# A change to a kernel

A Trainium2 kernel in raw Bass. Each change is traced through the code before it is run; then its result is given, and at the end why.

## The inputs

The reference program's inputs, by name, type and shape:

~~~text
x: float32 [32, 128, 128]
cond_1024: float32 [32, 128]
L0_cond_Wx: float32 [128, 128]
L0_cond_Wh: float32 [128, 128]
L0_cond_b: float32 [128]
L1_cond_w_q: float32 [128, 128]
L1_cond_b_q: float32 [128]
L1_cond_w_k: float32 [128, 128]
L1_cond_b_k: float32 [128]
L1_cond_w_v: float32 [128, 128]
L1_cond_b_v: float32 [128]
L1_cond_w_o: float32 [128, 128]
L1_cond_b_o: float32 [128]
L1_cond_w_f1: float32 [128, 512]
L1_cond_b_f1: float32 [512]
L1_cond_w_f2: float32 [512, 128]
L1_cond_b_f2: float32 [128]
L1_cond_w_ada: float32 [128, 768]
L1_cond_b_ada: float32 [768]
~~~

## The kernel

This version passes the check below. Parts that the changes do not touch are left out, as marked.

~~~python
import math
import numpy as np
import concourse.bass as bass
from concourse import mybir
from contextlib import ExitStack
F32 = mybir.dt.float32
F16 = mybir.dt.float16
I32 = mybir.dt.int32
ALU = mybir.AluOpType
ACT = mybir.ActivationFunctionType
AX = mybir.AxisListType
N, T, D = 32, 128, 128
H, HD = 16, 8
FF = 512
P = 128
TS = P // N
TILES = 4
STEPS = TS * TILES
GROUPS = T // STEPS
GW = TILES * D
PAIRW = 2 * TILES
NT = GROUPS * TILES
NH3 = 3 * H
VW = HD + 1
QBUFS = 4
# ... lines 26 to 35 left out
def nn(value):
    return max(value, 0) if isinstance(value, int) else value
class Chain:
    def __init__(self, eng, sem):
        self.eng, self.sem, self.base, self.n, self.per = eng, sem, 0, 0, None
    def start(self, step, per=None, behind=0):
        if per is None and isinstance(step, int) and step == 0:
            return
        if self.per is None:
            self.per = per or self.n
        self.base, self.n = self.per * step, behind
    def add(self, ins):
        self.n += 1
        ins.then_inc(self.sem, 1)
    def sync(self):
        self.eng.wait_ge(self.sem, self.base + self.n)
    def link(self, ins):
        self.add(ins)
        self.sync()
# ... lines 55 to 71 left out
def build(nc, x, cond, Wx, Wh, b, w_q, b_q, w_k, b_k, w_v, b_v, w_o, b_o, w_f1, b_f1, w_f2, b_f2, w_ada, b_ada, out):
# ... lines 73 to 75 left out
    with ctx:
        def sb(name, shape, dt=F32):
            return ctx.enter_context(nc.sbuf_tensor(name, shape, dt))
        def sem(name):
            return ctx.enter_context(nc.semaphore(name))
        def tiles(ap):
            return ap.rearrange("p (k d) -> p k d", k=TILES)
# ... lines 83 to 91 left out
        cond4 = sb("cond4", [P, TS, N])
        ident = sb("ident", [P, P])
        ident16 = sb("ident16", [P, P], F16)
        mask = sb("mask", [P, ROWG])
        ada = sb("ada", [P, 6 * D])
# ... lines 97 to 100 left out
        X1 = sb("X1", [P, GROUPS * GW])
        X2 = sb("X2", [P, GROUPS * GW])
        XN = [sb(f"XN{i}", [P, NT]) for i in range(2)]
        QK = sb("QK", [P, N, 8, T], F16)
        U1 = X2
# ... lines 106 to 108 left out
        LA, LB = sb("LA", [P, NT]), sb("LB", [P, NT])
# ... lines 110 to 113 left out
        xT_sb = sb("xT_sb", [P, GW])
        hsT = sb("hsT", [P, STEPS * N])
# ... lines 116 to 119 left out
        U0 = [sb(f"U0{i}", [P, TILES, D]) for i in range(2)]
        SQU = [sb(f"SQU{i}", [P, TILES, D]) for i in range(2)]
        UP = [sb(f"UP{i}", [P, TILES, D]) for i in range(2)]
        uT = [sb(f"uT{i}", [P, GW]) for i in range(2)]
# ... lines 124 to 133 left out
        QD = [Tq[i][:, :, :, :].rearrange("p a k d -> p (a k d)").bitcast(F16)[:, 0:4 * ROWG * T]
# ... lines 135 to 148 left out
        GA = place(GROUPS * GW)
        U3 = place(GROUPS * GW)
        o_ld = [place(2 * GW) for _ in range(2)]
        oT = [place(GW) for _ in range(2)]
        PA = [tiles(place(GW)) for _ in range(2)]
        SQ3 = [place(3 * GW).rearrange("p (a k d) -> p a k d", a=3, k=TILES) for _ in range(2)]
        spare = [Pb[i][:, :, :, :].rearrange("p j g q -> p (j g q)") for i in range(2)]
        vb, vsq, vT = ([spare[i][:, n * FF:(n + 1) * FF] for i in range(2)] for n in range(3))
        ssv = sb("ssv", [P, 2, TILES])
        RV = sb("RV", [P, 6, TILES])
        ps = ctx.enter_context(nc.psum_tensor("ps", [P, 8, 512], F32))
        rnn_w = sem("rnn_w")
        all_w = sem("all_w")
        x_in = [sem(f"x_in{i}") for i in range(2)]
        x_copied = sem("x_copied")
        pool_const = sem("pool_const")
        pool_chain = sem("pool_chain")
        condT_ps = sem("condT_ps")
        cond_ready = sem("cond_ready")
        ada_ps = sem("ada_ps")
        ada_used = sem("ada_used")
        setup_done = sem("setup_done")
        xT_ps = sem("xT_ps")
        xT_copied = sem("xT_copied")
        xw_ready = sem("xw_ready")
        h_ready = sem("h_ready")
        rnn_mm = sem("rnn_mm")
# ... lines 176 to 181 stand in the diff
        ru_ready = sem("ru_ready")
        ln_ready = sem("ln_ready")
        ru_ready3 = sem("ru_ready3")
        rv_max = sem("rv_max")
        rv_sqrt = sem("rv_sqrt")
        up_ready = sem("up_ready")
        uT_ps = sem("uT_ps")
        uT_copied = sem("uT_copied")
        qkv_ps = sem("qkv_ps")
        t_done = sem("t_done")
        sqt_done = sem("sqt_done")
        hs_ready = sem("hs_ready")
        hr_ready = sem("hr_ready")
        f_ready = sem("f_ready")
        q1_done = sem("q1_done")
        q2_done = sem("q2_done")
        v_ready = sem("v_ready")
        v_out = sem("v_out")
        d_ps = sem("d_ps")
        d_copied = sem("d_copied")
        s_ps = sem("s_ps")
        p_ready = sem("p_ready")
        pv_ps = sem("pv_ps")
        ot_copied = sem("ot_copied")
# ... lines 206 to 227 left out
        um_done3 = sem("um_done3")
        ln_ready3 = sem("ln_ready3")
        u_stored3 = sem("u_stored3")
        squ_done3 = sem("squ_done3")
        uss_done3 = sem("uss_done3")
        up_ready3 = sem("up_ready3")
        uT_ps3 = sem("uT_ps3")
        uT_copied3 = sem("uT_copied3")
        f1_ps = sem("f1_ps")
        v_done = sem("v_done")
        vsq_done = sem("vsq_done")
        vT_ps = sem("vT_ps")
        vT_copied = sem("vT_copied")
        f2_ps = sem("f2_ps")
        p2_done = sem("p2_done")
        ga2_ready = sem("ga2_ready")
        sqp2_ready = sem("sqp2_ready")
        sqg2_ready = sem("sqg2_ready")
        xg2_ready = sem("xg2_ready")
        r32_done = sem("r32_done")
        ab2_ready = sem("ab2_ready")
        tmp2_ready = sem("tmp2_ready")
        y_done = sem("y_done")
# ... lines 251 to 256 stand in the diff
        chain_pool = sem("chain_pool")
        chain_bn3 = sem("chain_bn3")
        chain_small3 = sem("chain_small3")
        chain_rv = sem("chain_rv")
        x1x2_done = sem("x1x2_done")
        qk_in = [sem(f"qk_in{i}") for i in range(QBUFS)]
        v_in, o_out = ([sem(f"{n}{i}") for i in range(2)] for n in ("v_in", "o_out"))
        o_in = [sem(f"o_in{i}") for i in range(2)]
        y_out = sem("y_out")
        hr_sqrt, low_done = sem("hr_sqrt"), sem("low_done")
        block = ctx.enter_context(nc.Block())
        def dram_pair(ap, i, s):
            v = ap.rearrange("n (i k s) d -> s n i k d", i=GROUPS // 2, s=TS)
            return v[s, :, bass.ds(i, 1), :, :].rearrange("n o k d -> n (o k) d")
        def pair_rows(store, i, s):
            return store[s * N:(s + 1) * N, bass.ds(i * 2 * GW, 2 * GW)].rearrange("n (k d) -> n k d", d=D)
        dram_tile = lambda ap, j, s: ap.rearrange("n (g k s) d -> s n g k d", g=GROUPS, s=TS)[s, :, bass.ds(j, 1), :, :].rearrange("n o k d -> n (o k) d")
        def rows4(ap, width=D):
            return ap.unsqueeze(1).broadcast_to([P, TILES, width])
        def cols(store, j, width):
            return store[:, bass.ds(j * width, width)]
        def per_tile(numbers, j):
            return cols(numbers, j, TILES).unsqueeze(2).broadcast_to([P, TILES, D])
# ... lines 280 to 282 left out
        def _(sp):
            def load_x(j, par):
                for s in range(TS):
                    sp.dma_start(tiles(cols(X1, j, GW))[s * N:(s + 1) * N, :, :], dram_tile(x, j, s)).then_inc(x_in[par], 16)
# ... lines 287 to 293 left out
            for dst, bias in ((ada, b_ada), (bo, b_o), (b1, b_f1), (b2, b_f2), (bqkv[:, 0:D], b_q), (bqkv[:, D:2 * D], b_k), (bqkv[:, 2 * D:3 * D], b_v)):
# ... lines 295 to 304 left out
            def store_v(j, par):
                sp.wait_ge(v_ready, j + 1)
                for s in range(TS):
# ... lines 308 to 324 left out
            def batch(i, u):
                n, par = QBUFS * i + u, u % 2
                last = isinstance(i, int) and i == N // QBUFS - 1
                if not last:
                    sp.wait_ge(s_ps, 2 * n + 2)
                    load_qk(n + QBUFS, u)
                if not (isinstance(n, int) and (n == 0 or n == N - 1)):
                    sp.wait_ge(pv_ps, n)
                    load_v(n + 1, 1 - par)
                if not (isinstance(n, int) and n < 3):
# ... lines 335 to 340 left out
            def load_o(i, par):
                sp.wait_ge(oT_ps, nn(2 * i - 2))
                for s in range(TS):
# ... lines 344 to 346 left out
            def store_y(i):
                sp.wait_ge(y_done, 2 * i + 2)
                for s in range(TS):
                    sp.dma_start(dram_pair(out, i, s), pair_rows(X2, i, s)).then_inc(y_out, 16)
            with sp.Fori(0, GROUPS // 2) as i:
                store_y(i)
            sp.wait_ge(y_out, 16 * TS * (GROUPS // 2))
        @block.gpsimd
        def _(pool):
            G = nc.gpsimd
            G.memset(ident[:, :], 0.0).then_inc(pool_chain, 1)
            G.memset(ones_row[:, :], 1.0).then_inc(pool_const, 1)
            G.memset(Vaug[:, :, :, :], 1.0).then_inc(pool_const, 1)
            G.memset(ones[:, :], 1.0).then_inc(pool_chain, 1)
            for i in range(2):
                G.memset(Vb[i][:, :], 0.0).then_inc(pool_const, 1)
            pool.wait_ge(pool_chain, 2)
            G.affine_select(out=ident[:, :], in_=ident[:, :], compare_op=ALU.not_equal, fill=1.0, base=0,
                            pattern=[[-1, P]], channel_multiplier=1).then_inc(pool_chain, 1)
            pool.wait_ge(pool_chain, 3)
            G.tensor_copy(ident16[:, :], ident[:, :]).then_inc(pool_const, 1)
            def copy_x(j, par, loads):
                pool.wait_ge(x_in[par], 64 * loads)
                pool.wait_ge(xT_ps, nn(j - 1))
                G.tensor_tensor(x_st[par][:, :, :], tiles(cols(X1, j, GW)), ones[:, :].unsqueeze(2).broadcast_to([P, TILES, D]),
                                ALU.mult).then_inc(x_copied, 1)
# ... lines 373 to 398 stand in the diff
                pool.wait_ge(uT_ps, nn(j - 1))
                G.tensor_tensor(UP[par][:, :, :], tiles(cols(U1, j, GW)), per_tile(RU, j), ALU.mult).then_inc(up_ready, 1)
            def scale_v(j, par):
                pool.wait_ge(hr_ready, j + 1)
                pool.wait_ge(v_out, 64 * j)
                f = HS[:, 2 * TILES * H:NH].unsqueeze(2).broadcast_to([P, TILES * H, HD])
                G.tensor_tensor(Vaug[:, :, :, 0:HD].rearrange("p k h d -> p (k h) d"), heads(par, 2), f, ALU.mult).then_inc(v_ready, 1)
            def low_parts(j, par):
                pool.wait_ge(q1_done, 2 * j + 2)
                for i in range(2):
                    G.tensor_tensor(QK12[par][i][:, :, 1 + i, :], heads(par, i), QK12[par][i][:, :, 0, :], ALU.subtract).then_inc(low_done, 1)
            def project(j, par, pair=None):
                scale_v(j, par)
                if pair is not None:
                    clip_u(j + 2, par, pair)
                low_parts(j, par)
# ... lines 415 to 421 stand in the diff
                for u in range(2):
                    project(2 * i + u, u, i + 1)
            project(GROUPS - 2, 0)
            project(GROUPS - 1, 1)
            def gated(j, par):
                pool.wait_ge(p_done, j + 1)
                G.tensor_tensor(tiles(cols(GA, j, GW)), PA[par][:, :, :], rows4(ada[:, 2 * D:3 * D]), ALU.mult).then_inc(ga_ready, 1)
                pool.wait_ge(ga_ready, j + 1)
                pool.wait_ge(r3_done, nn(j - 1))
                G.tensor_tensor(SQ3[par][:, 2, :, :], tiles(cols(GA, j, GW)), tiles(cols(X1, j, GW)), ALU.mult).then_inc(xg_ready, 1)
            by_pairs(pool, gated)
            pool.wait_ge(ab_ready, 1)
            def update(j, done):
                G.tensor_tensor(tiles(cols(GA, j, GW)), tiles(cols(GA, j, GW)), per_tile(BE, j), ALU.mult).then_inc(done, 1)
            by_pairs(pool, lambda j, par: update(j, tmp_ready))
            def modulate3(j, par):
                pool.wait_ge(u0_done3, j + 1)
                G.tensor_tensor(tiles(cols(U3, j, GW)), tiles(cols(U3, j, GW)), rows4(ada[:, 4 * D:5 * D]), ALU.mult).then_inc(um_done3, 1)
            by_pairs(pool, modulate3)
            def gated2(j, par):
                pool.wait_ge(p2_done, j + 1)
                G.tensor_tensor(tiles(cols(GA, j, GW)), PA[par][:, :, :], rows4(ada[:, 5 * D:6 * D]), ALU.mult).then_inc(ga2_ready, 1)
                pool.wait_ge(ga2_ready, j + 1)
                pool.wait_ge(r32_done, nn(j - 1))
                G.tensor_tensor(SQ3[par][:, 2, :, :], tiles(cols(GA, j, GW)), tiles(cols(X2, j, GW)), ALU.mult).then_inc(xg2_ready, 1)
            def clip_u3(j, par):
                pool.wait_ge(uT_ps3, nn(j - 1))
                G.tensor_tensor(UP[par][:, :, :], tiles(cols(U3, j, GW)), per_tile(RU, j), ALU.mult).then_inc(up_ready3, 1)
# ... lines 450 to 465 left out
        def _(act):
            A = nc.scalar
            def group(i, par):
                for s in range(STEPS):
                    act.wait_ge(rnn_mm, STEPS * i + s + 1)
                    A.activation(hsT[:, s * N:(s + 1) * N], ps[:, par, s * N:(s + 1) * N], ACT.Tanh).then_inc(h_ready, 1)
            by_pairs(act, group)
            def square_u(j, par, store, stored, summed, squared):
                act.wait_ge(stored, j + 1)
                act.wait_ge(summed, nn(j - 1))
                A.activation(SQU[par][:, :, :], tiles(cols(store, j, GW)), ACT.Square).then_inc(squared, 1)
            for u in range(2):
                square_u(GROUPS - 2 + u, u, U1, u_stored, uss_done, squ_done)
            def copy_uT(j, par, bank, done, readers, count, copied):
                act.wait_ge(done, j + 1)
                act.wait_ge(readers, nn(count))
                A.activation(uT[par][:, :], ps[:, bank, :], ACT.Copy).then_inc(copied, 1)
            def copy_d(j, k):
                act.wait_ge(d_ps, TILES * j + k + 1)
                src = ps[:, 6 + k % 2, :].bitcast(F16).rearrange("p (g s n) -> p g s n", g=8, s=TS)
                dst = QK[:, :, :, bass.ds(STEPS * j + TS * k, TS)].rearrange("p n g s -> p g s n")
                A.activation(dst, src, ACT.Copy).then_inc(d_copied, 1)
            def project(j, par, last=False):
# ... lines 489 to 493 left out
                if not last:
                    copy_uT(j + 1, 1 - par, 1 - par, uT_ps, qkv_ps, TILES * j, uT_copied)
                lag, lag2 = (not (isinstance(j, int) and j < n) for n in (1, 2))
# ... lines 497 to 505 left out
                act.wait_ge(d_ps, nn(TILES * (j - 1)))
# ... lines 507 to 515 left out
            project(GROUPS - 1, 1, last=True)
# ... lines 517 to 520 left out
            def exps(n, par):
                for hf in range(2):
                    act.wait_ge(s_ps, 2 * n + hf + 1)
                    act.wait_ge(pv_ps, nn(n - 1))
                    A.activation(Pb[par][:, 2 * hf:2 * hf + 2, :, :].rearrange("p j g q -> p (j g q)"),
                                 ps[:, 2 * hf:2 * hf + 2, :].rearrange("p j c -> p (j c)"),
# ... lines 527 to 532 left out
            def squares(j, par, p_sem, sqp, ga_sem, sqg, summed):
                act.wait_ge(p_sem, j + 1)
                act.wait_ge(summed, nn(j - 1))
                A.activation(SQ3[par][:, 0, :, :], PA[par][:, :, :], ACT.Square).then_inc(sqp, 1)
                act.wait_ge(ga_sem, j + 1)
                A.activation(SQ3[par][:, 1, :, :], tiles(cols(GA, j, GW)), ACT.Square).then_inc(sqg, 1)
            def after_attention(j, par):
                act.wait_ge(oT_ps, j + 1)
                act.wait_ge(wo_ps, nn(j - 1))
                A.activation(oT[par][:, :], ps[:, 3 * par, :], ACT.Copy).then_inc(oT_copied, 1)
                if not (isinstance(j, int) and j == 0):
# ... lines 544 to 550 left out
            def scaled(j, dst, src, numbers, done):
                for k in range(TILES):
                    at = bass.ds(j * GW + k * D, D)
                    ins = A.activation(dst[:, at], src[:, at], ACT.Copy, scale=numbers[:, bass.ds(TILES * j + k, 1)])
                ins.then_inc(done, 1)
            act.wait_ge(ab_ready, 1)
            by_pairs(act, lambda j, par: scaled(j, X2, X1, AL, ax_ready))
            act.wait_ge(ln_ready3, 1)
            by_pairs(act, lambda j, par: scaled(j, U3, X2, LA, xs_done3))
# ... lines 560 to 563 left out
            def copy_vT(j, k):
                act.wait_ge(vT_ps, TILES * j + k + 1)
                act.wait_ge(f2_ps, nn(TILES * j + k - 1))
                A.activation(vT[k % 2], ps[:, 5, :], ACT.Copy).then_inc(vT_copied, 1)
# ... lines 568 to 570 left out
            def hidden(j, par, last=False):
                lag = not (isinstance(j, int) and j == 0)
# ... lines 573 to 576 left out
                if not last:
# ... lines 578 to 583 left out
                if not last:
# ... lines 585 to 595 left out
            hidden(GROUPS - 1, 1, last=True)
# ... lines 597 to 602 left out
        def _(dve):
            V = nc.vector
            small = Chain(dve, chain_small)
# ... lines 606 to 609 left out
            V.tensor_copy(h0T[:, :], ps[:, 2, 0:N]).then_inc(h_ready, 1)
            V.tensor_copy(cond4[:, :, :], ps[:, 2, 0:N].unsqueeze(1).broadcast_to([P, TS, N])).then_inc(cond_ready, 1)
            def copy_xT(j):
                dve.wait_ge(xT_ps, j + 1)
                dve.wait_ge(xw_ready, j)
                V.tensor_copy(xT_sb[:, :], ps[:, 4, :]).then_inc(xT_copied, 1)
            def add_ada():
                all_rows = {0: 5, 1: 6}
                dve.wait_ge(all_w, 14 * 16)
                for half, bank in all_rows.items():
                    c = 3 * D * half
                    dve.wait_ge(ada_ps, half + 1)
                    V.tensor_tensor(ada[:, c:c + 3 * D], ada[:, c:c + 3 * D], ps[:, bank, 0:3 * D], ALU.add).then_inc(ada_used, 1)
                dve.wait_ge(ada_used, 2)
                for c in (D, 4 * D):
                    V.tensor_scalar_add(ada[:, c:c + D], ada[:, c:c + D], 1.0).then_inc(ada_used, 1)
                dve.wait_ge(ada_used, 4)
                V.memset(carry[:, :], 0.0).then_inc(setup_done, 1)
            def statistics(store, j, par, chain):
                for k in range(TILES):
                    chain.add(V.bn_stats(st[par][:, k, :], store[:, bass.ds(j * GW + k * D, D)]))
            def combine(par, chain):
                chain.sync()
                V.memset(carry[:, 1:2], 0.0)
                for k in range(TILES):
# ... lines 635 to 645 stand in the diff
                combine(0, bn)
                bn.sync()
                keep(j, bn)
            bn = Chain(dve, chain_bn)
            def rsqrt(dst, src, xh, w, chain):
                chain.add(V.tensor_scalar(xh, src, -0.5, None, ALU.mult))
                chain.link(V.tensor_scalar(dst.bitcast(I32), src.bitcast(I32), -0.5, 1597463007.0, ALU.mult, ALU.add))
                for _ in range(3):
                    chain.link(V.tensor_tensor(w, dst, dst, ALU.mult))
                    chain.link(V.tensor_tensor(w, w, xh, ALU.mult))
                    chain.link(V.scalar_tensor_tensor(dst, w, 1.5, dst, ALU.add, ALU.mult))
            def ln_coefficients(at, w, xn, chain, ready):
                link, add = chain.link, chain.add
                mean, var = MV[:, at, 0], MV[:, at, 1]
                def row(i):
                    return S[:, i, 0:w]
                link(V.tensor_tensor(row(6), mean, mean, ALU.mult))
                link(V.tensor_tensor(row(7), row(6), var, ALU.add))
                add(V.tensor_scalar(xn[:, at], row(7), float(D), None, ALU.mult))
                link(V.tensor_scalar(row(0), row(7), float(D), EPS2, ALU.mult, ALU.max))
                rsqrt(row(9), row(0), row(6), row(7), chain)
                link(V.tensor_tensor(row(1), row(0), row(9), ALU.mult))
                link(V.tensor_scalar(row(8), row(1), EPS, MAXT, ALU.max, ALU.min))
                z = row(8)
# ... lines 670 to 675 left out
                link(V.tensor_scalar(SI[:, 1, 0:w], yi, 0x7FFFFF, 0x3F800000, ALU.bitwise_and, ALU.bitwise_or))
                m = SI[:, 1, 0:w].bitcast(F32)
                add(V.tensor_scalar(row(13), SI[:, 0, 0:w], -127.0, None, ALU.add))
                link(V.tensor_scalar(row(6), m, 1.0, None, ALU.add))
                link(V.reciprocal(row(7), row(6)))
                link(V.scalar_tensor_tensor(row(6), m, -1.0, row(7), ALU.add, ALU.mult))
                link(V.tensor_tensor(row(7), row(6), z, ALU.subtract))
                link(V.tensor_tensor(row(6), row(7), row(12), ALU.mult))
                link(V.tensor_tensor(row(10), row(6), z, ALU.add))
                z_or_m = row(10)
                link(V.tensor_tensor(row(11), z_or_m, z_or_m, ALU.mult))
                w2 = row(11)
                link(V.tensor_scalar(row(6), w2, 1.0 / 15, None, ALU.mult))
                src, to = 6, 7
                for k in (13, 11, 9, 7, 5, 3):
                    link(V.scalar_tensor_tensor(row(to), row(src), 1.0 / k, w2, ALU.add, ALU.mult))
                    src, to = to, src
                link(V.scalar_tensor_tensor(row(to), row(src), 1.0, z_or_m, ALU.add, ALU.mult))
                src, to = to, src
                link(V.scalar_tensor_tensor(row(to), row(13), 0.5 * math.log(2.0), row(src), ALU.mult, ALU.add))
                link(V.tensor_tensor(row(12), row(to), row(9), ALU.mult))
                link(V.tensor_tensor(row(6), row(12), row(12), ALU.mult))
                link(V.tensor_tensor(row(7), row(6), var, ALU.mult))
                link(V.tensor_scalar(row(14), row(7), LN_EPS, None, ALU.add))
# ... lines 700 to 710 stand in the diff
            def clip_factors(at, w, chain, ready):
                row = lambda i: S[:, i, 0:w]
                chain.link(V.tensor_scalar(row(16), USS[:, at], EPS2, None, ALU.max))
                rsqrt(row(17), row(16), row(18), row(19), chain)
                V.tensor_scalar(RU[:, at], row(17), CLIP, 1.0, ALU.mult, ALU.min).then_inc(ready, 1)
            def row(i):
                return S[:, i, :]
            ln1, clip1, front1 = Chain(dve, chain_ln), Chain(dve, chain_clip), Chain(dve, chain_front)
            def clip_pair(i):
                for u in range(2):
                    sum_u(2 * i + u, u, squ_done, uss_done)
# ... lines 722 to 753 stand in the diff
                q, k = QK12[par]
                V.tensor_copy(q[:, :, 2:4, :].rearrange("p h b d -> p h (b d)"), q[:, :, 0:2, :].rearrange("p h b d -> p h (b d)"))
                V.tensor_copy(k[:, :, 1, :], k[:, :, 0, :])
                V.tensor_copy(k[:, :, 3, :], k[:, :, 2, :]).then_inc(q2_done, 1)
            hd = Chain(dve, chain_heads)
            def project(j, par):
                hd.start(j)
                for k in range(TILES):
                    dve.wait_ge(qkv_ps, TILES * j + k + 1)
                    if k == 0:
                        dve.wait_ge(v_ready, nn(j - 1))
                        dve.wait_ge(low_done, nn(2 * (j - 1)))
                    V.tensor_tensor(Tq[par][:, :, k, :], ps[:, 2 + k, 0:3 * D].rearrange("p (a d) -> p a d", a=3),
                                    bqkv[:, :].rearrange("p (a d) -> p a d", a=3), ALU.add).then_inc(t_done, 1)
                dve.wait_ge(sqt_done, TILES * (j + 1))
                dve.wait_ge(v_ready, j)
                hs, tot = HS[:, 0:NH], HS[:, NH:]
                hd.link(V.reduce_sum(hs, SQT[:, :, :, :].rearrange("p a k (h d) -> p (a k h) d", d=HD), AX.X))
                hd.link(V.reduce_sum(tot, hs.rearrange("p (a h) -> p a h", h=H), AX.X))
                V.tensor_scalar(HS[:, :], HS[:, :], EPS2, None, ALU.max).then_inc(hs_ready, 1)
                if not (isinstance(j, int) and j == 0):
                    repeat_parts(j - 1, 1 - par)
                dve.wait_ge(hr_sqrt, j + 1)
# ... lines 777 to 794 left out
            def mask_q(n, buf, loads):
                par = buf % 2
                dve.wait_ge(qk_in[buf], 16 * loads)
                dve.wait_ge(s_ps, nn(2 * n - 2))
                for g in range(ROWG):
                    ins = V.tensor_scalar(QD[par][:, :, g, :], QKb[buf][:, 0:4, :], mask[:, g:g + 1], None, ALU.mult)
                ins.then_inc(qd_ready, 1)
            def evacuate(n, par):
                dve.wait_ge(pv_ps, n + 1)
                V.tensor_copy(OTs[par][:, :, :], ps[:, 4 + 3 * par, :].rearrange("p (j q) -> p j q", j=4)).then_inc(ot_copied, 1)
            def normal(n, par, sent):
                dve.wait_ge(o4_ps, n + 1)
                o4 = ps[:, 5 + par, :].rearrange("p (h c) -> p h c", c=32)
# ... lines 808 to 814 left out
            def batch(i, u):
                n, par = QBUFS * i + u, u % 2
                first, last = (isinstance(i, int) and i == k for k in (0, N // QBUFS - 1))
                if not (last and u >= 2):
# ... lines 819 to 864 left out
            def after_attention(j, par):
                dve.wait_ge(wo_ps, j + 1)
                V.tensor_tensor(PA[par][:, :, :], tiles(ps[:, 1 + par, :]), rows4(bo[:, :]), ALU.add).then_inc(p_done, 1)
                if not (isinstance(j, int) and j == 0):
# ... lines 869 to 873 left out
            bn3 = Chain(dve, chain_bn3)
            def new_x(j, par):
                lag = not (isinstance(j, int) and j == 0)
# ... lines 877 to 881 left out
                V.tensor_tensor(cols(X2, j, GW), cols(X2, j, GW), cols(GA, j, GW), ALU.add).then_inc(x2_done, 1)
# ... lines 883 to 894 left out
            def centre(j):
                dve.wait_ge(xs_done3, j + 1)
                V.tensor_tensor(tiles(cols(U3, j, GW)), tiles(cols(U3, j, GW)), per_tile(LB, j), ALU.subtract).then_inc(u0_done3, 1)
            def shift(j):
                dve.wait_ge(um_done3, j + 1)
                V.tensor_tensor(tiles(cols(U3, j, GW)), tiles(cols(U3, j, GW)), rows4(ada[:, 3 * D:4 * D]), ALU.add).then_inc(u_stored3, 1)
            def normalise(j, par):
                centre(j)
                if not (isinstance(j, int) and j == 0):
# ... lines 904 to 909 left out
            def v_tile(j, k):
                dve.wait_ge(f1_ps, TILES * j + k + 1)
                dve.wait_ge(vsq_done, nn(TILES * j + k - 1))
                dve.wait_ge(vT_ps, nn(TILES * j + k - 1))
                V.tensor_tensor(vb[k % 2], ps[:, 1 + k, :], b1[:, :], ALU.add).then_inc(v_done, 1)
            rvc = Chain(dve, chain_rv)
# ... lines 916 to 919 left out
            def second(j, par):
# ... lines 921 to 925 left out
                for k in range(TILES):
                    ins = V.scalar_tensor_tensor(PA[par][:, k, :], ps[:, 6 + par, k * D:(k + 1) * D], RV[:, 4, k:k + 1], b2[:, :],
                                                 ALU.mult, ALU.add)
                ins.then_inc(p2_done, 1)
            def sum2(j, par):
                sum3(j, par, sqp2_ready, sqg2_ready, xg2_ready, r32_done)
            def hidden(j, par):
                lag, lag2 = (not (isinstance(j, int) and j < n) for n in (1, 2))
# ... lines 934 to 950 left out
            def add_x1(j):
                dve.wait_ge(ax2_ready, j + 1)
                V.tensor_tensor(cols(X2, j, GW), cols(X2, j, GW), cols(X1, j, GW), ALU.add).then_inc(x1x2_done, 1)
            def add_update(j):
                dve.wait_ge(tmp2_ready, j + 1)
                dve.wait_ge(x1x2_done, j + 1)
                V.tensor_tensor(cols(X2, j, GW), cols(X2, j, GW), cols(GA, j, GW), ALU.add).then_inc(y_done, 1)
            def final(j, par):
                add_x1(j)
                if not (isinstance(j, int) and j == 0):
# ... lines 961 to 964 left out
        def _(pe):
            mm = nc.tensor.matmul
            turn = nc.tensor.transpose
            def x_transpose(j, par, k):
                if k == 0:
                    pe.wait_ge(x_copied, j + 1)
                    pe.wait_ge(xT_copied, j)
                ins = turn(ps[:, 4, k * P:(k + 1) * P], x_st[par][:, k, :], ident[:, :])
                if k == TILES - 1:
                    ins.then_inc(xT_ps, 1)
            def x_transposes(j, par):
                for k in range(TILES):
                    x_transpose(j, par, k)
            def x_product(j, par, k):
                if k == 0:
                    pe.wait_ge(xT_copied, j + 1)
                ins = mm(ps[:, par, k * P:(k + 1) * P], wx_sb[:, :], xT_sb[:, k * P:(k + 1) * P], start=False, stop=False, skip_group_check=True)
                if k == TILES - 1:
                    ins.then_inc(xw_ready, 1)
            def bias(par, k):
                mm(ps[:, par, k * P:(k + 1) * P], b_row[:, :], ones_row[:, :], start=k == 0, stop=False, skip_group_check=True)
            def rnn_step(i, s, par):
                pe.wait_ge(h_ready, STEPS * i + s + 1)
                rhs = hsT[:, (s - 1) * N:s * N] if s else (hsT[:, (STEPS - 1) * N:] if not (isinstance(i, int) and i == 0) else h0T[:, :])
                for c in range(0, D, 32):
# ... lines 990 to 999 stand in the diff
            pe.wait_ge(pool_chain, 3)
            pe.wait_ge(rnn_w, 64)
            turn(ps[:, 2, 0:N], cond_sb[:, :], ident[0:N, 0:N]).then_inc(condT_ps, 1)
            x_transposes(0, 0)
            for k in range(TILES):
                bias(0, k)
            for k in range(TILES):
                x_product(0, 0, k)
            def ada_piece(n):
                if n == 0:
                    pe.wait_ge(all_w, 14 * 16)
                    pe.wait_ge(cond_ready, 1)
                ins = mm(ps[:, 5 + n // 3, (n % 3) * D:(n % 3 + 1) * D], cond4[:, :, :].rearrange("p s n -> p (s n)"),
                         wada_sb[:, n * D:(n + 1) * D], start=True, stop=True)
                if n % 3 == 2:
                    ins.then_inc(ada_ps, 1)
            def group(i, par, last=False):
                ada_at = {0: {9: 0, 11: 1}, 1: {4: 2, 8: 3, 10: 4, 13: 5}}.get(i, {}) if isinstance(i, int) else {}
                x_at, bias_at, product_at = {1: 0, 2: 1, 3: 2, 5: 3}, {6: 0, 7: 1, 9: 2, 10: 3}, {11: 0, 13: 1, 14: 2, 15: 3}
                first = isinstance(i, int) and i == 0
# ... lines 1020 to 1028 stand in the diff
                        bias(1 - par, bias_at[s])
                    if s in product_at and not last:
                        x_product(i + 1, 1 - par, product_at[s])
                    if s in ada_at:
                        ada_piece(ada_at[s])
            group(0, 0)
            group(1, 1)
            with pe.Fori(1, GROUPS // 2 - 1) as i:
                for u in range(2):
                    group(2 * i + u, u)
# ... lines 1039 to 1045 stand in the diff
                for k in range(TILES):
                    ins = turn(ps[:, bank, k * P:(k + 1) * P], UP[par][:, k, :], ident[:, :])
                ins.then_inc(done, 1)
            def split_transposes(j, k, parity):
                if k == 0:
                    pe.wait_ge(q2_done, j + 1)
                pe.wait_ge(d_copied, nn(TILES * j + k - 1))
                dst = ps[:, 6 + k % 2, :].bitcast(F16)
                for g in range(8):
                    h0 = H * k + 4 * (g % 4)
                    src = QK12[parity][g // 4][:, h0:h0 + 4, :, :].rearrange("p h b d -> p (h b d)")
                    ins = turn(dst[:, g * P:(g + 1) * P], src, ident16[:, :])
                ins.then_inc(d_ps, 1)
            def products(j, par, at):
                pe.wait_ge(uT_copied, j + 1)
                for k in at:
                    pe.wait_ge(t_done, nn(TILES * (j - 1) + k + 1))
                    mm(ps[:, 2 + k, 0:3 * D], uT[par][:, k * P:(k + 1) * P], wqkv_sb[:, :], start=True, stop=True).then_inc(qkv_ps, 1)
            def project(j, par, last=0):
                lag, lag2 = (not (isinstance(j, int) and j < n) for n in (1, 2))
                for k in range(2):
                    if lag2:
                        split_transposes(j - 2, 2 + k, par)
                if last < 2:
# ... lines 1070 to 1073 left out
                if last < 2:
                    products(j + 1, 1 - par, (2, 3))
                if not last:
# ... lines 1077 to 1085 left out
            project(GROUPS - 2, 0, last=1)
            project(GROUPS - 1, 1, last=2)
# ... lines 1088 to 1093 left out
            def scores(n, buf, hf):
                if hf == 0:
                    pe.wait_ge(qd_ready, n + 1)
                pe.wait_ge(p_ready, nn(2 * n + hf - 1))
                for j in (2 * hf, 2 * hf + 1):
                    ins = mm(ps[:, j, :], QKb[buf][:, 4 + j, :], QD[buf % 2][:, j, :, :].rearrange("p g q -> p (g q)"), start=True, stop=True)
                ins.then_inc(s_ps, 1)
            def weighted(n, par, hf, loads):
                if hf == 0:
                    pe.wait_ge(v_in[par], 16 * loads)
                    pe.wait_ge(ot_copied, nn(n - 1))
                pe.wait_ge(p_ready, 2 * n + hf + 1)
                for j in (2 * hf, 2 * hf + 1):
                    for g in range(ROWG):
                        h = 4 * j + g
                        ins = mm(ps[32 * g:32 * g + 32, 4 + 3 * par, j * T:(j + 1) * T], Vb[par][:, VW * h:VW * h + 32],
                                 Pb[par][:, j, g, :], start=True, stop=True)
                if hf == 1:
                    ins.then_inc(pv_ps, 1)
            def back(n, par):
                pe.wait_ge(ot_copied, n + 1)
                pe.wait_ge(o_norm, nn(n - 1))
                for j in range(4):
                    ins = turn(ps[:, 5 + par, j * P:(j + 1) * P], OTs[par][:, j, :], ident[:, :])
                ins.then_inc(o4_ps, 1)
            def batch(i, u):
                n, par = QBUFS * i + u, u % 2
                first = isinstance(i, int) and i == 0
# ... lines 1122 to 1132 left out
            def o_transposes(j, par):
                pair = j // 2
                pe.wait_ge(o_in[pair % 2], 64 * (pair // 2 + 1))
                pe.wait_ge(oT_copied, nn(j - 1))
                for k in range(TILES):
                    at = TILES * par + k
                    ins = turn(ps[:, 3 * par, k * P:(k + 1) * P], o_ld[pair % 2][:, at * D:(at + 1) * D], ident[:, :])
                ins.then_inc(oT_ps, 1)
            def o_products(j, par):
                pe.wait_ge(oT_copied, j + 1)
                pe.wait_ge(p_done, nn(j - 1))
                for k in range(TILES):
                    ins = mm(ps[:, 1 + par, k * D:(k + 1) * D], oT[par][:, k * P:(k + 1) * P], wo_sb[:, :], start=True, stop=True)
                ins.then_inc(wo_ps, 1)
# ... lines 1147 to 1152 left out
            def f1(j, k, par):
                if k == 0:
                    pe.wait_ge(uT_copied3, j + 1)
                pe.wait_ge(v_done, nn(TILES * (j - 1) + k + 1))
                mm(ps[:, 1 + k, :], uT[par][:, k * P:(k + 1) * P], w1_sb[:, :], start=True, stop=True).then_inc(f1_ps, 1)
            def v_transposes(j, k):
                pe.wait_ge(v_done, TILES * j + k + 1)
                pe.wait_ge(vT_copied, nn(TILES * j + k))
                for c in range(FF // P):
                    ins = turn(ps[:, 5, c * P:(c + 1) * P], vb[k % 2][:, c * P:(c + 1) * P], ident[:, :])
                ins.then_inc(vT_ps, 1)
            def f2(j, k, par):
                pe.wait_ge(vT_copied, TILES * j + k + 1)
                if k == 0:
                    pe.wait_ge(p2_done, nn(j - 1))
                for c in range(FF // P):
                    ins = mm(ps[:, 6 + par, k * D:(k + 1) * D], vT[k % 2][:, c * P:(c + 1) * P], w2_sb[:, c, :], start=c == 0, stop=c == 3)
                ins.then_inc(f2_ps, 1)
            def hidden(j, par, last=False):
                for k in range(TILES):
                    v_transposes(j, k)
                    if k == 0 and not last:
# ... lines 1175 to 1177 left out
                    elif not last:
# ... lines 1179 to 1181 left out
                    elif not (isinstance(j, int) and j == 0):
# ... lines 1183 to 1192 left out
            hidden(GROUPS - 1, 1, last=True)
# ... lines 1194 to 1212 left out
~~~

## The check

Each version is built for the chip and then run in the instruction-level simulator with its race detector on. The run must end, and the outputs must be finite and agree with the reference within bounds. A version can fail by a data race, a semaphore race, a deadlock, NaN or inf, wrong values, a read of memory that it has not written, or a refusal by the build. The simulator fills memory that was never written with NaN and refuses most reads of bytes that still belong to an earlier tile.

## Change 1, to the kernel above

~~~diff
--- before.py
+++ after.py
@@ -176,6 +176,7 @@
         hT_ready = sem("hT_ready")
         x1_added = sem("x1_added")
         u0_done = sem("u0_done")
+        u0_last = sem("u0_last")
         u_stored = sem("u_stored")
         squ_done = sem("squ_done")
         uss_done = sem("uss_done")
@@ -251,6 +252,7 @@
         chain_bn = sem("chain_bn")
         chain_small = sem("chain_small")
         chain_ln = sem("chain_ln")
+        chain_centre = sem("chain_centre")
         chain_clip = sem("chain_clip")
         chain_front = sem("chain_front")
         chain_heads = sem("chain_heads")
@@ -373,26 +375,36 @@
             for j in range(4):
                 copy_x(j, j % 2, j // 2 + 1)
             pool.wait_ge(setup_done, 1)
-            def modulate(j, par, store, c0, from_ln, chain, stored, squared):
-                pool.wait_ge(from_ln, j + 1)
-                chain.start(j)
-                chain.link(G.tensor_tensor(U0[par][:, :, :], U0[par][:, :, :], rows4(ada[:, c0 + D:c0 + 2 * D]), ALU.mult))
-                G.tensor_tensor(tiles(cols(store, j, GW)), U0[par][:, :, :], rows4(ada[:, c0:c0 + D]), ALU.add).then_inc(stored, 1)
+            def modulate(j, par, centred, value):
+                pool.wait_ge(centred, value)
+                chain1.start(j)
+                chain1.link(G.tensor_tensor(U0[par][:, :, :], U0[par][:, :, :], rows4(ada[:, D:2 * D]), ALU.mult))
+                G.tensor_tensor(tiles(cols(U1, j, GW)), U0[par][:, :, :], rows4(ada[:, 0:D]), ALU.add).then_inc(u_stored, 1)
             chain1 = Chain(pool, chain_pool)
             def square(j, par):
                 pool.wait_ge(u_stored, j + 1)
                 pool.wait_ge(uss_done, nn(j - 1))
                 G.tensor_tensor(SQU[par][:, :, :], tiles(cols(U1, j, GW)), tiles(cols(U1, j, GW)), ALU.mult).then_inc(squ_done, 1)
+            def centre(j, par):
+                pool.wait_ge(u_stored, nn(j - 1))
+                centre1.start(j)
+                centre1.link(G.tensor_tensor(U0[par][:, :, :], tiles(cols(X1, j, GW)), per_tile(LA, j), ALU.mult))
+                G.tensor_tensor(U0[par][:, :, :], U0[par][:, :, :], per_tile(LB, j), ALU.subtract).then_inc(u0_done, 1)
+            centre1 = Chain(pool, chain_centre)
             def pair(i):
                 for u in range(2):
                     copy_x(2 * i + 4 + u, u, i + 3)
+                pool.wait_ge(ln_ready, i + 1)
                 for u in range(2):
-                    modulate(2 * i + u, u, U1, 0, u0_done, chain1, u_stored, squ_done)
+                    centre(2 * i + u, u)
+                    modulate(2 * i + u, u, u0_done, 2 * i + u + 1)
                     square(2 * i + u, u)
             pair(0)
             pair(1)
+            pool.wait_ge(ln_ready, GROUPS // 2 - 1)
             for u in range(2):
-                modulate(GROUPS - 4 + u, u, U1, 0, u0_done, chain1, u_stored, squ_done)
+                centre(GROUPS - 4 + u, u)
+                modulate(GROUPS - 4 + u, u, u0_done, GROUPS - 3 + u)
                 square(GROUPS - 4 + u, u)
             def clip_u(j, par, pair):
                 pool.wait_ge(ru_ready, pair + 1)
@@ -415,7 +427,7 @@
             for u in range(2):
                 clip_u(u, u, 0)
             for u in range(2):
-                modulate(GROUPS - 2 + u, u, U1, 0, u0_done, chain1, u_stored, squ_done)
+                modulate(GROUPS - 2 + u, u, u0_last, u + 1)
             project(0, 0, 1)
             project(1, 1, 1)
             with pool.Fori(1, GROUPS // 2 - 1) as i:
@@ -635,11 +647,11 @@
                     chain.add(V.bn_aggr(mv[:, k, :], st[par][:, k, :]))
             def keep(j, chain):
                 chain.link(V.tensor_copy(MV[:, bass.ds(TILES * j, TILES), :], mv[:, :, :]))
-            def states(j):
+            def states(j, par):
                 bn.start(j)
                 dve.wait_ge(hT_ready, j + 1)
                 dve.wait_ge(x_copied, j + 1)
-                V.tensor_tensor(tiles(cols(X1, j, GW)), tiles(cols(X1, j, GW)), tiles(ps[:, 2, :]), ALU.add).then_inc(x1_added, 1)
+                V.tensor_tensor(tiles(cols(X1, j, GW)), tiles(cols(X1, j, GW)), tiles(ps[:, 2 + par, :]), ALU.add).then_inc(x1_added, 1)
                 dve.wait_ge(x1_added, j + 1)
                 V.memset(carry[:, 0:1], 0.0)
                 statistics(X1, j, 0, bn)
@@ -700,11 +712,6 @@
                 rsqrt(row(15), row(14), row(6), row(7), chain)
                 link(V.tensor_tensor(LA[:, at], row(12), row(15), ALU.mult))
                 V.tensor_tensor(LB[:, at], LA[:, at], mean, ALU.mult).then_inc(ready, 1)
-            def front(j, par, src, chain, stored, out_sem):
-                chain.start(j)
-                dve.wait_ge(stored, nn(j - 1))
-                chain.link(V.tensor_tensor(U0[par][:, :, :], tiles(cols(src, j, GW)), per_tile(LA, j), ALU.mult))
-                V.tensor_tensor(U0[par][:, :, :], U0[par][:, :, :], per_tile(LB, j), ALU.subtract).then_inc(out_sem, 1)
             def sum_u(j, par, squared, summed):
                 dve.wait_ge(squared, j + 1)
                 V.reduce_sum(cols(USS, j, TILES), SQU[par][:, :, :], AX.X).then_inc(summed, 1)
@@ -722,32 +729,36 @@
                 clip1.start(i)
                 dve.wait_ge(uss_done, 2 * i + 2)
                 clip_factors(bass.ds(PAIRW * i, PAIRW), PAIRW, clip1, ru_ready)
-            def pair(i, last=False):
-                states(2 * i + 1)
+            def pair(i, last=False, next_xT=True):
+                states(2 * i + 1, 1)
                 if not last:
                     copy_xT(2 * i + 3)
                 ln1.start(i)
                 ln_coefficients(bass.ds(PAIRW * i, PAIRW), PAIRW, XN[0], ln1, ln_ready)
                 if not last:
-                    states(2 * i + 2)
-                    copy_xT_behind(i)
-                dve.wait_ge(ln_ready, i + 1)
-                for u in range(2):
-                    front(2 * i + u, u, X1, front1, u_stored, u0_done)
+                    if next_xT:
+                        copy_xT(2 * i + 4)
+                    states(2 * i + 2, 0)
                 if not (isinstance(i, int) and i == 0):
+                    if last:
+                        front_pair()
                     clip_pair(i - 1)
-            def copy_xT_behind(i):
-                if not (isinstance(i, int) and i == GROUPS // 2 - 2):
-                    copy_xT(2 * i + 4)
+            def front_pair():
+                dve.wait_ge(ln_ready, GROUPS // 2)
+                for par in range(2):
+                    at = (GROUPS - 2 + par)
+                    dve.wait_ge(u_stored, GROUPS - 3 + par)
+                    front1.link(V.tensor_tensor(U0[par][:, :, :], tiles(cols(X1, at, GW)), per_tile(LA, at), ALU.mult))
+                    V.tensor_tensor(U0[par][:, :, :], U0[par][:, :, :], per_tile(LB, at), ALU.subtract).then_inc(u0_last, 1)
             copy_xT(0)
             copy_xT(1)
-            states(0)
+            states(0, 0)
             copy_xT(2)
             add_ada()
             pair(0)
             with dve.Fori(1, GROUPS // 2 - 2) as i:
                 pair(i)
-            pair(GROUPS // 2 - 2)
+            pair(GROUPS // 2 - 2, next_xT=False)
             pair(GROUPS // 2 - 1, last=True)
             def repeat_parts(j, par):
                 dve.wait_ge(low_done, 2 * j + 2)
@@ -990,10 +1001,10 @@
                     ins = mm(ps[c:c + 32, par, s * N:(s + 1) * N], wh_sb[:, c:c + 32], rhs, start=False, stop=s == STEPS - 1,
                              skip_group_check=True)
                 ins.then_inc(rnn_mm, 1)
-            def h_transpose(i, k):
+            def h_transpose(i, par, k):
                 if k == 0:
-                    pe.wait_ge(x1_added, i)
-                ins = turn(ps[:, 2, k * P:(k + 1) * P], hsT[:, k * P:(k + 1) * P], ident[:, :])
+                    pe.wait_ge(x1_added, nn(i - 1))
+                ins = turn(ps[:, 2 + par, k * P:(k + 1) * P], hsT[:, k * P:(k + 1) * P], ident[:, :])
                 if k == TILES - 1:
                     ins.then_inc(hT_ready, 1)
             pe.wait_ge(pool_const, 5)
@@ -1020,9 +1031,9 @@
                 for s in range(STEPS):
                     rnn_step(i, s, par)
                     if s == 0 and not first:
-                        h_transpose(i - 1, TILES - 1)
+                        h_transpose(i - 1, 1 - par, TILES - 1)
                     if s % TS == 0 and s:
-                        h_transpose(i, s // TS - 1)
+                        h_transpose(i, par, s // TS - 1)
                     if s in x_at and not last:
                         x_transpose(i + 1, 1 - par, x_at[s])
                     if s in bias_at and not last:
@@ -1039,7 +1050,7 @@
             group(GROUPS - 2, 0)
             group(GROUPS - 1, 1, last=True)
             pe.wait_ge(h_ready, STEPS * GROUPS + 1)
-            h_transpose(GROUPS - 1, TILES - 1)
+            h_transpose(GROUPS - 1, 1, TILES - 1)
             def u_transposes(j, par, bank, ready, copied, copies, done):
                 pe.wait_ge(ready, j + 1)
                 pe.wait_ge(copied, nn(copies))
~~~

### Trace

1. The hunks, in order.
 - Semaphores `u0_last` and `chain_centre` are added.
 - Pool: `modulate` takes its wait semaphore and value. A new `centre` does the two LA/LB operations on `U0[par]`. `pair(i)` waits `ln_ready`, then runs centre, modulate and square. Groups 4 and 5 likewise, and groups 6 and 7 wait `u0_last`.
 - DVE: `states` reads PSUM bank `2 + par`. `front` is removed, `copy_xT(2i+4)` moves before `states(2i+2)`, and `front_pair` handles groups 6 and 7.
 - PE: `h_transpose` writes bank `2 + par` and waits `x1_added >= i-1`.

2. Constants: TS=4, STEPS=16, GROUPS=8, GW=512, PAIRW=8. Pool pairs 0 and 1 cover groups 0..3, the next block covers 4 and 5, and the last covers 6 and 7. Two more semaphores stay small against the 256 on the core, of which some are reserved, with under 200 names printed.

3. Chain values. `centre1.start(0)` returns at once. The link gives n=1 and waits 1. At j=1, per becomes 1, base 1, and the wait is 2. At j=5 the wait is 6, after six increments. `chain1` counts the same way, to 8 at j=7. `front1` is never started, so base stays 0 and its links wait 1 and then 2. The subtract increments `u0_last`, not the chain. The counts agree.

4. Does `centre` read LA, LB and X1 too early? Pool pair i waits `ln_ready >= i+1`. That increment sits on the LB write, issued after the LA write was linked and waited. Columns PAIRW*i..+8 are groups 2i and 2i+1. The X1 columns were added earlier, and DVE waited `x1_added` before its statistics. Groups 4 and 5 wait `ln_ready >= 3`, which is DVE pair 2. Every producer is waited for.

5. U0 reuse on Pool. `pool.wait_ge(u_stored, nn(j - 1))`: at j=2 the value 1 means tile 0, the last user of `U0[0]`, has been added and stored. At j=5 the value 4 covers tile 3. The in-place steps are separated by the chain wait, then `u0_done` at `2i+u+1` (5 and 6 for groups 4 and 5), then the `chain1` wait. The Trainium skill's GPSIMD warning that consecutive Pool instructions are no barrier is met by those waits.

6. U0 passing between engines at the end. DVE's `front_pair` waits `u_stored >= GROUPS - 3 + par`, that is 5 and 6, so tiles 4 and 5 have left `U0[0]` and `U0[1]`. It waits `ln_ready >= 4` before reading LA and LB. Pool `modulate(6)` and `modulate(7)` wait `u0_last` 1 and 2. Ordered both ways.

7. Operands: Pool uses only SBUF here (X1, LA, LB, U0), with the same broadcast form as `clip_u`, and subtract is already used by `low_parts`. The rule that GpSimd has no PSUM access is kept. Bank 2/3 reads remain on DVE, with one PSUM input.

8. Bank parity. PE group i writes bank 2+par at steps 4, 8 and 12, and the fourth piece in group i+1 step 0 with `1 - par`, which is the parity of i. The tail uses 1 for group 7. DVE uses `states(0, 0)`, `states(2i+1, 1)`, `states(2i+2, 0)`. They match.

9. Can PE overwrite a bank still being read? At i=2 the wait is `x1_added >= 1`, so states(0) has finished with bank 2. At i=3 it is 2, so states(1) has finished with bank 3. At i=7 it is 6, states(5). At i=0 and 1 nothing earlier has used the bank for hidden states. Printed RNN-phase PSUM uses are 0 and 1 (RNN), 2 (condition transpose), 4 (xT), 5 and 6 (ada), so bank 3 is free.

10. Bank 2 or 3 against the first `products`, since PE's own last wait has dropped from 7 to 6. `products(0, ...)` waits `uT_copied >= 1`. ACT runs `square_u` for groups 6 and 7 before its projection, waiting `u_stored` 7 and 8. Those need `modulate(6)` and `modulate(7)`, hence `u0_last`, hence `front_pair`, which follows states(7) and states(6) on DVE. The loosened wait is covered by that chain. The lines with the first product calls are left out, but the wait inside `products` is printed.

11. Does moving `copy_xT(2i+4)` before `states(2i+2)` make a cycle? DVE pair 0 waits `xT_ps >= 5`. PE finishes x_transposes(4) at group 3 step 5, needing `x_copied >= 5` (Pool's copy_x(4), issued before its `ln_ready` wait) and `xT_copied >= 4` (copy_xT(3), earlier). PE passes step 4's h_transpose on `x1_added >= 2`, which states(1) has supplied. The old wait of 3 would have blocked there; the new one does not.

12. Middle trip, DVE i=1 (the only Fori trip). states(3), copy_xT(5), then copy_xT(6) needs `xT_ps` 7 from group 5 step 5. Group 5 step 4 waits `x1_added >= 4`, from states(3). copy_x(6) and copy_x(7) open Pool pair 1, whose predecessor needs only `ln_ready` 1. copy_x(7) needs `xT_ps >= 6`, from group 4, whose wait on 3 is met by states(2). At DVE pair 2, copy_xT(7) needs group 6 step 5, whose wait is 5, from states(4). states(7) needs group 7's wait of 6, from states(5). No cycle.

13. Square/sum cycle. Pool square(2) needs `uss_done` 1, from clip_pair(0) in DVE pair 1, which waits only squares 0 and 1. square(4) and square(5) need 3 and 4, from clip_pair(1) in pair 2, which waits squares 2 and 3. `front_pair` needs `u_stored` 6, which asks no sum beyond 3. clip_pair(2) follows it. No cycle.

14. Removed DVE wait on `ln_ready` for pairs 0..2: does anything on DVE then touch the unfinished LB operation? It reads LA and MV columns of its pair and writes LB. states(2i+2) writes other MV columns, and the next coefficients write other LA/LB columns. S rows are last read by the linked LA operation. `clip_factors` uses rows 16..19 and waits its own chain. It closes on disjoint bytes.

15. Weighing: no race, cycle or wrong value was found. The riskiest new access is PE's use of bank 2+par under the looser `x1_added` wait, closed by `pe.wait_ge(x1_added, nn(i - 1))` with two banks and, at the end, by `u0_last` feeding `u_stored`. The forecast is a pass, with the left-out lines as remaining doubt.

Verdict before the run: it passes the check (chance of passing: 88 in 100).

### Result

The version passed the check.

## Why change 1 passed

A near version failed with a semaphore race:

~~~text
SemaphoreRace: DVE (I-2987) increments semaphore 119:u0_done from 6 to 7 and is not ordered after Pool (I-596)'s wait for it >= 6, which can be met by Pool (I-594) (incremented it to 6) and also by this update: on hardware the wait may pass after either.
~~~

From that version to this one (the hunks that bear on the fault; one other is left out):

~~~diff
--- before.py
+++ after.py
@@ -177,4 +177,5 @@
         x1_added = sem("x1_added")
         u0_done = sem("u0_done")
+        u0_last = sem("u0_last")
         u_stored = sem("u_stored")
         squ_done = sem("squ_done")
@@ -375,9 +376,9 @@
                 copy_x(j, j % 2, j // 2 + 1)
             pool.wait_ge(setup_done, 1)
-            def modulate(j, par, store, c0, from_ln, chain, stored, squared):
-                pool.wait_ge(from_ln, j + 1)
-                chain.start(j)
-                chain.link(G.tensor_tensor(U0[par][:, :, :], U0[par][:, :, :], rows4(ada[:, c0 + D:c0 + 2 * D]), ALU.mult))
-                G.tensor_tensor(tiles(cols(store, j, GW)), U0[par][:, :, :], rows4(ada[:, c0:c0 + D]), ALU.add).then_inc(stored, 1)
+            def modulate(j, par, centred, value):
+                pool.wait_ge(centred, value)
+                chain1.start(j)
+                chain1.link(G.tensor_tensor(U0[par][:, :, :], U0[par][:, :, :], rows4(ada[:, D:2 * D]), ALU.mult))
+                G.tensor_tensor(tiles(cols(U1, j, GW)), U0[par][:, :, :], rows4(ada[:, 0:D]), ALU.add).then_inc(u_stored, 1)
             chain1 = Chain(pool, chain_pool)
             def square(j, par):
@@ -404,5 +405,5 @@
             for u in range(2):
                 centre(GROUPS - 4 + u, u)
-                modulate(GROUPS - 4 + u, u, U1, 0, u0_done, chain1, u_stored, squ_done)
+                modulate(GROUPS - 4 + u, u, u0_done, GROUPS - 3 + u)
                 square(GROUPS - 4 + u, u)
             def clip_u(j, par, pair):
@@ -427,5 +428,5 @@
                 clip_u(u, u, 0)
             for u in range(2):
-                modulate(GROUPS - 2 + u, u, U1, 0, u0_done, chain1, u_stored, squ_done)
+                modulate(GROUPS - 2 + u, u, u0_last, u + 1)
             project(0, 0, 1)
             project(1, 1, 1)
@@ -749,5 +750,5 @@
                     dve.wait_ge(u_stored, GROUPS - 3 + par)
                     front1.link(V.tensor_tensor(U0[par][:, :, :], tiles(cols(X1, at, GW)), per_tile(LA, at), ALU.mult))
-                    V.tensor_tensor(U0[par][:, :, :], U0[par][:, :, :], per_tile(LB, at), ALU.subtract).then_inc(u0_done, 1)
+                    V.tensor_tensor(U0[par][:, :, :], U0[par][:, :, :], per_tile(LB, at), ALU.subtract).then_inc(u0_last, 1)
             copy_xT(0)
             copy_xT(1)
~~~

The place most exposed is the handover of centring. Pool now centres tiles 0 to 5 and counts them on `u0_done`, while DVE centres tiles 6 and 7.

In the near version `front_pair` also ended in `.then_inc(u0_done, 1)`. DVE waited `u_stored >= GROUPS - 3 + par`, which is 5 for `par` 0. That proves tile 4 stored and says nothing of tile 5. Pool's `modulate(5)` waits `u0_done >= 6`, meant for `centre(5)`. DVE's update could supply the sixth count, so the wait could pass before Pool's own subtract had landed. The message says this: DVE (I-2987) takes the semaphore "from 6 to 7" and is not ordered after Pool (I-596)'s wait, which I-594 was meant to meet.

Here DVE ends in `.then_inc(u0_last, 1)` and Pool calls `modulate(GROUPS - 2 + u, u, u0_last, u + 1)`. Each semaphore then has one incrementing engine: `u0_done` counts 1 to 6 on Pool, `u0_last` 1 and 2 on DVE. In the kernel before the change the printed increments of `u0_done` all came from DVE's `front`.

The rule is that a wait must not be meetable by another increment that is ordered neither after the wait nor after the increments the wait counts; the message reports a breach of it. Effect on a chip: not run.

The trace in hindsight. Step 6 came nearest: it recounted `u_stored` 5 and 6 and `u0_last` 1 and 2, but did not ask whether DVE's increments could meet a Pool wait on `u0_done`, the fault of the near version. Step 15 ranked the `x1_added` wait first instead.

One false step, harmless: step 12, "whose predecessor needs only `ln_ready` 1". Pool's `pair(0)` also runs `copy_x(4)` and `copy_x(5)`, which wait `x_in` and `xT_ps` 3 and 4; PE supplies those in groups 1 and 2, so no cycle follows.

Step 10 relied partly on left-out first calls of the projection, and step 2 on semaphores not printed. The pass settles both for the simulator.

To carry over. When work counted on one semaphore is split between two engines, check for each wait whether the other engine's increment is ordered after it or after the increments it counts; a wait on an earlier tile's store gives neither order.
